# ScalarE's per-step ordering in the GRU recurrence: sigmoid reads of the gate banks, bias reseeding of PSUM, and peeling of the first round

A Trainium2 kernel in raw Bass, reviewed for correctness before it was run.

## The reference

~~~python
import numpy as np
import jax
import jax.numpy as jnp
def _softmax(x, axis=-1):
    return jax.nn.softmax(x, axis=axis)
def _gelu(x):
    return jax.nn.gelu(x, approximate=True)
def _silu(x):
    return jax.nn.silu(x)
def _sigmoid(x):
    return jax.nn.sigmoid(x)
def _layernorm(x, axis=-1, eps=1e-05):
    m = jnp.mean(x, axis=axis, keepdims=True)
    v = jnp.var(x, axis=axis, keepdims=True)
    return (x - m) / jnp.sqrt(v + eps)
def _scatter_add(tgt, idx, src, axis=0):
    return tgt.at[idx].add(src)
def _segment_sum(src, seg, n):
    return jax.ops.segment_sum(src, seg, n)
kernel_name = 'mk_cond_resid_d2_seqx_r4_56b5e0'
def setup_inputs(seed: int=0):
    np.random.seed(seed)
    _w = jnp.asarray
    def _rec_inputs():
        import jax
        import jax.numpy as jnp
        _rk = jax.random.key(seed)
        x = -0.000125 + 0.9999 * jax.random.normal(jax.random.fold_in(_rk, 1), (128, 64, 512), jnp.float32)
        _lenS = 64 - jax.random.randint(jax.random.fold_in(_rk, 7), (128,), 0, max(1, 64 // 4) + 1, jnp.int32)
        _lenS2 = 64 - jax.random.randint(jax.random.fold_in(_rk, 8), (128,), 0, max(1, 64 // 4) + 1, jnp.int32)
        cond_2048 = 0.000782532 + 0.100527 * jax.random.normal(jax.random.fold_in(_rk, 11), (128, 512), jnp.float32)
        return (x, cond_2048)
    x, cond_2048 = _rec_inputs()
    def _L0_cond_setup():
        import jax, jax.numpy as jnp
        import numpy as np
        key = jax.random.key(seed)
        k1, k2, k3 = jax.random.split(key, 3)
        B, L, D, K = (4, 1024, 512, 4)
        x = jax.random.normal(k1, (B, L, D), dtype=jnp.float32)
        w = jax.random.normal(k2, (K, 1, D), dtype=jnp.float32) * 0.1
        b = jax.random.normal(k3, (D,), dtype=jnp.float32) * 0.1
        return {'x': x, 'w': w, 'b': b}
    _L0_cond_all = _L0_cond_setup()
    _L0_cond_in = {k: v for k, v in _L0_cond_all.items() if k in ('b',)}
    del _L0_cond_all
    def _L1_cond_setup():
        import jax, jax.numpy as jnp
        import numpy as np
        B, T, D = (16, 128, 512)
        key = jax.random.key(seed)
        k0, k1, k2, k3 = jax.random.split(key, 4)
        scale = 1.0 / np.sqrt(D)
        return {'initial_state': jax.random.normal(k0, (B, D), jnp.float32), 'inputs': jax.random.normal(k1, (B, T, D), jnp.float32), 'W_ih': jax.random.normal(k2, (D, 3 * D), jnp.float32) * scale, 'W_hh': jax.random.normal(k3, (D, 3 * D), jnp.float32) * scale, 'b_ih': jnp.zeros((3 * D,), jnp.float32), 'b_hh': jnp.zeros((3 * D,), jnp.float32)}
    _L1_cond_all = _L1_cond_setup()
    _L1_cond_in = {k: v for k, v in _L1_cond_all.items() if k in ('W_ih', 'W_hh', 'b_ih', 'b_hh')}
    del _L1_cond_all
    return {'x': x, 'cond_2048': cond_2048, 'L0_cond_b': _L0_cond_in['b'], 'L1_cond_W_ih': _L1_cond_in['W_ih'], 'L1_cond_W_hh': _L1_cond_in['W_hh'], 'L1_cond_b_ih': _L1_cond_in['b_ih'], 'L1_cond_b_hh': _L1_cond_in['b_hh']}
def reference(x, cond_2048, L0_cond_b, L1_cond_W_ih, L1_cond_W_hh, L1_cond_b_ih, L1_cond_b_hh):
    import jax
    import jax.numpy as jnp
    def _L0_cond_ref(x, w, b):
        import jax, jax.numpy as jnp
        import numpy as np
        K = w.shape[0]
        D = x.shape[-1]
        y = jax.lax.conv_general_dilated(x, w, window_strides=(1,), padding=[(K - 1, 0)], feature_group_count=D, dimension_numbers=('NWC', 'WIO', 'NWC'))
        return y + b
    def _L1_cond_ref(initial_state, inputs, W_ih, W_hh, b_ih, b_hh):
        import jax, jax.numpy as jnp
        import numpy as np
        B, T, D = (16, 128, 512)
        def cell(h, x):
            gi = x @ W_ih + b_ih
            gh = h @ W_hh + b_hh
            i_r, i_z, i_n = jnp.split(gi, 3, axis=-1)
            h_r, h_z, h_n = jnp.split(gh, 3, axis=-1)
            r = jax.nn.sigmoid(i_r + h_r)
            z = jax.nn.sigmoid(i_z + h_z)
            n = jnp.tanh(i_n + r * h_n)
            h_new = (1.0 - z) * n + z * h
            return (h_new, h_new)
        xs = jnp.swapaxes(inputs, 0, 1)
        _, hs = jax.lax.scan(cell, initial_state, xs)
        return jnp.swapaxes(hs, 0, 1)
    x = x + _L0_cond_ref(x, cond_2048[:, None, :], L0_cond_b)
    x = x + _L1_cond_ref(cond_2048, x, L1_cond_W_ih, L1_cond_W_hh, L1_cond_b_ih, L1_cond_b_hh)
    return x
_drawn_inputs = setup_inputs
def setup_inputs(seed=0):
    import zlib
    import numpy as np
    out = dict(_drawn_inputs(seed))
    spreads = {'L1_cond_b_ih': (0.0, 0.1), 'L1_cond_b_hh': (0.0, 0.272)}
    factors = {}
    for name, (base, spread) in spreads.items():
        noise = np.random.default_rng([zlib.crc32(name.encode()), seed]).standard_normal(out[name].shape)
        drawn = base * np.exp(spread * noise) if base else spread * noise
        out[name] = jnp.asarray(drawn.astype(out[name].dtype))
    for name, factor in factors.items():
        out[name] = (out[name] * factor).astype(out[name].dtype)
    return out
~~~

## The kernel before

This version failed with a data race:

~~~text
RaceCondition: Single-core race (core 0)
WRITE(bank0) without proper synchronization with prior op READ(bank0) which is Activation instruction #133, but this WRITE is only synchronized with Activation instructions through #129.
Prior Instruction I-617 : ACT Activation wait:S[gh_r_done]>=R[Activation_tmp_611] out=[dt.float32@r_90_set:[[512, 128], [1, 512]]] in=[dt.float32@bank0_set:[[512, 128], [1, 512]], 0, 1, 0] func=ActivationFunctionType.Sigmoid  update:S[r_ready]++1
Current Instruction I-618 : ACT Activation out=[dt.float32@bank0_set:[[512, 128], [1, 512]]] in=[dt.float32@bias_rz_83_set:[[1024, 128], [1, 512]], 0, 1, 0] func=ActivationFunctionType.Copy  update:S[bias_r_put]++1
~~~

~~~python
from contextlib import ExitStack
import concourse.bass as bass
from concourse import mybir
P = 128
F32 = mybir.dt.float32
F32R = mybir.dt.float32r
ALU = mybir.AluOpType
ACT = mybir.ActivationFunctionType
KW = 4
RING = 4
SLICE = 32
PIECE = 8
BANK = 512
def conv_residual_gru(
    nc: bass.Bass,
    x: bass.AP,
    taps: bass.AP,
    conv_b: bass.AP,
    w_ih: bass.AP,
    w_hh: bass.AP,
    b_ih: bass.AP,
    b_hh: bass.AP,
    out: bass.AP,
):
    B, T, D = x.shape
    K = taps.shape[0]
    NG = w_ih.shape[1]
    assert B == P and 2 * T == P and NG == 3 * D and D == 4 * P == BANK and K >= T and taps.shape[1] == D
    KB = D // P
    CH = D // (2 * P)
    GROUPS = P // SLICE
    PIECES = SLICE // PIECE
    NPIECE = CH * GROUPS * PIECES
    QUAD = 32
    QUADS = P // QUAD
    BPAIRS = BANK // P
    NBANK = CH * P // BPAIRS
    PBANKS = PIECE // BPAIRS
    STRIPS = P // SLICE
    def x_strip(k, q):
        c, g = k // 2, k % 2 * 2 + q // 2
        return c * 2 * P + q % 2 * P + g * SLICE
    R, Z, N = 0, D, 2 * D
    GROUP_BANKS = NBANK // (CH * GROUPS)
    GCOLS = T * 2 * SLICE
    xres = nc.dram_tensor("xres", [2, KB, B, T, 2 * SLICE], F32, kind="Internal").ap()
    top = [2048]
    def place(name, cols, dtype=F32, parts=P):
        t = nc.alloc_sbuf_tensor_at(name, [parts, cols], dtype, offset=top[0])
        top[0] += cols * KW
        return t
    x0_at = top[0]
    x_sb = [place(f"x_sb{c}", B * P) for c in range(CH)]
    x1_at = x0_at + B * P * KW
    toep1_at = top[0]
    top[0] += T * P * KW
    diag_at = top[0]
    diag = [place(f"diag{n}", PIECE * P) for n in range(2)]
    conv_bias = place("conv_bias", D)
    ident = place("ident", P + T)
    window_at = top[0]
    window = place("window", P + T, F32R)
    in_matrix = place("in_matrix", T)
    taps_at = top[0]
    taps_hi, taps_lo = (place(n, CH * P, F32R) for n in ("taps_hi", "taps_lo"))
    toep0_at = top[0]
    top[0] = toep1_at
    toep_span = place("toep_span", (toep0_at - toep1_at) // KW + T * P)
    to_toep0 = (toep0_at - toep1_at) // KW
    toep = [toep_span[:, to_toep0:to_toep0 + T * P], toep_span[:, 0:T * P]]
    stage_at = top[0]
    stages = [place("stage0", GCOLS)]
    assert top[0] <= nc.SBUF_PARTITION_SIZE_BYTES - 64
    QUARTER = B // 4
    assert QUARTER * P == GCOLS
    top[0] = x1_at + 3 * GCOLS * KW
    stages.append(place("stage1", GCOLS))
    assert top[0] == toep1_at
    top[0] = toep0_at
    stages.append(place("stage2", GCOLS))
    assert T * P // 2 == GCOLS and GROUPS == 4
    top[0] = x0_at
    kept = place("kept", GROUPS * GCOLS)
    top[0] = x0_at + (GROUPS - 1) * GCOLS * KW
    stages.append(place("stage3", GCOLS))
    assert top[0] <= x1_at
    top[0] = stage_at
    taps_sb = place("taps_sb", CH * P)
    taps_plus = place("taps_plus", CH * P)
    lag0_row = place("lag0_row", 1)
    top[0] = taps_at
    h = place("h", D)
    assert top[0] <= toep0_at
    top[0] = window_at
    x0_stored = place("x0_stored", D // 2)
    assert top[0] <= taps_at
    top[0] = toep0_at
    raw = [place(f"w_{name}_raw", KB * NG) for name in ("ih", "hh")]
    assert top[0] <= stage_at + GCOLS * KW
    top[0] = x1_at
    hi, lo = [], []
    for name in ("ih", "hh"):
        hi.append(place(f"w_{name}_hi", KB * NG, F32R))
        lo.append(place(f"w_{name}_lo", KB * NG, F32R))
    assert top[0] <= diag_at
    top[0] = diag_at
    hT_hi, hT_lo, xT_hi, xT_lo = (place(n, D, F32R) for n in ("hT_hi", "hT_lo", "xT_hi", "xT_lo"))
    x0_kept = place("x0_kept", D // 2)
    assert top[0] <= diag_at + (2 * PIECE * P + D) * KW
    top[0] = toep0_at
    bias_ih, bias_hh, bias_rz = place("bias_ih", NG), place("bias_hh", NG), place("bias_rz", N)
    xT = place("xT", D)
    x_quads1, x_quads2, xt0 = place("x_quads1", D), place("x_quads2", D), place("xt0", D)
    assert top[0] <= toep0_at + KB * NG * KW
    out_t0, out_t1 = place("out_t0", D), place("out_t1", D)
    r, z, n_gate = (place(n, D) for n in ("r", "z", "n_gate"))
    reset_h, pre_n = (place(n, D) for n in ("reset_h", "pre_n"))
    h_less_n = place("h_less_n", D)
    assert top[0] <= stage_at + GCOLS * KW
    top[0] = x0_at
    xt1, xt2, xt3 = (place(f"xt{n}", D) for n in (1, 2, 3))
    x_quads0, x_quads3 = place("x_quads0", D), place("x_quads3", D)
    out_t2, out_t3 = place("out_t2", D), place("out_t3", D)
    assert top[0] <= x0_at + GCOLS * KW
    xt = [xt0, xt1, xt2, xt3]
    x_quads = [x_quads0, x_quads1, x_quads2, x_quads3]
    out_t = [out_t0, out_t1, out_t2, out_t3]
    def stage(g):
        if g >= GROUPS:
            return kept[:, (g - GROUPS) * GCOLS:(g - GROUPS + 1) * GCOLS]
        return stages[g][:, :]
    ctx = ExitStack()
    with ctx:
        bank = [ctx.enter_context(nc.psum_tensor(f"bank{n}", [P, BANK], F32)) for n in range(8)]
        ps_r, ps_z, ps_in, ps_hn, _, ps_hT = bank[:6]
        ps_x0 = (bank[4], ps_hn)
        def sem(name):
            return ctx.enter_context(nc.semaphore(name))
        taps_loaded = sem("taps_loaded")
        lag0_row_set = sem("lag0_row_set")
        taps_plus_ready = sem("taps_plus_ready")
        taps_hi_ready = sem("taps_hi_ready")
        taps_lo_ready = sem("taps_lo_ready")
        window_ready = sem("window_ready")
        in_matrix_set = sem("in_matrix_set")
        x_loaded = [sem(f"x_loaded{c}") for c in range(CH)]
        shift_done = sem("shift_done")
        toep_even_ready = sem("toep_even_ready")
        toep_odd_ready = sem("toep_odd_ready")
        bias_loaded = sem("bias_loaded")
        diag_zeroed = sem("diag_zeroed")
        ident_set = sem("ident_set")
        diag_ready = sem("diag_ready")
        conv_done = sem("conv_done")
        stage_ready = sem("stage_ready")
        xres_stored = [sem(f"xres_stored{g}") for g in range(CH * GROUPS)]
        group0_stored = [sem(f"group0_stored{n}") for n in range(2)]
        group1_stored = [sem(f"group1_stored{n}") for n in range(2)]
        early_stored = sem("early_stored")
        raw_loaded = [sem(f"raw_loaded_{name}") for name in ("ih", "hh")]
        w_hi_ready = sem("w_hi_ready")
        w_lo_ready = sem("w_lo_ready")
        w_lo_pool_ready = sem("w_lo_pool_ready")
        h0_loaded = sem("h0_loaded")
        x0_stored_loaded = sem("x0_stored_loaded")
        x0_kept_ready = sem("x0_kept_ready")
        bias_ih_loaded = sem("bias_ih_loaded")
        bias_hh_loaded = sem("bias_hh_loaded")
        bias_rz_ready = sem("bias_rz_ready")
        xt_loaded = [sem(f"xt_loaded{n}") for n in range(RING)]
        x_quads_loaded = [sem(f"x_quads_loaded{n}") for n in range(RING)]
        xT0_done = sem("xT0_done")
        xT0_hi_ready = sem("xT0_hi_ready")
        xT0_lo_ready = sem("xT0_lo_ready")
        xT_ready = sem("xT_ready")
        xT_hi_ready = sem("xT_hi_ready")
        xT_lo_ready = sem("xT_lo_ready")
        hT_done = sem("hT_done")
        hT_hi_ready = sem("hT_hi_ready")
        hT_lo_ready = sem("hT_lo_ready")
        gi_done = sem("gi_done")
        gh_r_done = sem("gh_r_done")
        gh_n_done = sem("gh_n_done")
        gh_z_done = sem("gh_z_done")
        first_bias_added = sem("first_bias_added")
        bias_r_put, bias_z_put, bias_in_put, bias_hn_put = (sem(f"bias_{g}_put") for g in ("r", "z", "in", "hn"))
        r_ready = sem("r_ready")
        reset_h_ready = sem("reset_h_ready")
        pre_n_ready = sem("pre_n_ready")
        n_ready = sem("n_ready")
        h_less_n_ready = sem("h_less_n_ready")
        z_ready = sem("z_ready")
        z_part_ready = sem("z_part_ready")
        h_ready = sem("h_ready")
        out_ready = sem("out_ready")
        out_stored = [sem(f"out_stored{n}") for n in range(RING)]
        ROUNDS = T // RING
        assert T % RING == 0 and ROUNDS >= 3
        def rounds(eng, peel_first, body):
            if peel_first:
                for u in range(RING):
                    body(0, u)
            with eng.Fori(1 if peel_first else 0, ROUNDS - 1) as i:
                for u in range(RING):
                    body(i, u)
            for u in range(RING):
                body(ROUNDS - 1, u)
        def first(i, u):
            return not isinstance(i, bass.RuntimeValue) and i == 0 and u == 0
        def last(i, u):
            return not isinstance(i, bass.RuntimeValue) and i == ROUNDS - 1 and u == RING - 1
        def split_order(which):
            parts = [(k, g) for k in range(KB) for g in (R, Z, N)] if which == 0 else \
                    [(k, g) for g in (R, N, Z) for k in range(KB)]
            return [(k, g, slice(k * NG + g, k * NG + g + D)) for k, g in parts]
        def on_pool(which, k, g):
            return (k > 0 and g == N) if which == 0 else (k >= 2 and g == Z)
        def number(which, k, g):
            parts = [(w, kk, gg) for w in range(which + 1) for kk, gg, _ in split_order(w)]
            parts = parts[:parts.index((which, k, g)) + 1]
            return sum(on_pool(*part) == on_pool(which, k, g) for part in parts)
        LOW_DVE, LOW_POOL = number(1, 1, Z), number(1, KB - 1, Z)
        def low_weights(eng, which, cols):
            return eng.tensor_tensor(lo[which][:, cols], raw[which][:, cols],
                                     hi[which][:, cols].bitcast(F32), ALU.subtract)
        block = ctx.enter_context(nc.Block())
        def to_toeplitz(copy, u):
            first = toep_span[:, u * PIECE:(u + 1) * PIECE]
            both = bass.AP(first.tensor, first.offset,
                           [first.ap[0], [to_toep0, CH], [T * PIECE, P // PIECE], [1, PIECE]])
            return copy(both, bank[u % 8][:, 0:CH * P].rearrange("p (c n i) -> p c n i", c=CH, i=PIECE),
                        in_matrix[:, u:u + 1])
        def load_taps(eng, half):
            for_both = taps[K - T:K, :].rearrange("s (c h i) -> s h c i", c=CH, h=2)[:, half]
            eng.dma_start(taps_sb[half * T:(half + 1) * T, :].rearrange("s (c i) -> s c i", c=CH),
                          for_both).then_inc(taps_loaded, 16)
        def store_times(eng, g, u0, u1, done):
            columns = slice(u0 * 2 * SLICE, u1 * 2 * SLICE)
            eng.dma_start(xres[g % 2, g // 2, :, u0:u1, :].rearrange("b u e -> b (u e)"),
                         stage(g)[:, columns]).then_inc(done, 16)
        late_groups = range(GROUPS, CH * GROUPS)
        @block.sync
        def _(sp):
            def load_x(c, b0, b1):
                for half in range(2):
                    ch = (2 * c + half) * P
                    sp.dma_start(
                        x_sb[c][half * T:(half + 1) * T, b0 * P:b1 * P].rearrange("s (b i) -> s b i", i=P),
                        x[b0:b1, :, ch:ch + P].rearrange("b s i -> s b i"),
                    ).then_inc(x_loaded[c], 16)
            def store_group(g):
                sp.wait_ge(stage_ready, (g + 1) * GROUP_BANKS)
                sp.dma_start(xres[g % 2, g // 2].rearrange("b u e -> b (u e)"), stage(g)).then_inc(xres_stored[g], 16)
            load_taps(sp, 0)
            load_x(0, 0, B)
            load_x(1, 0, 3 * QUARTER)
            sp.wait_ge(stage_ready, GROUP_BANKS)
            store_times(sp, 0, 0, T // 2, group0_stored[0])
            sp.wait_ge(stage_ready, 2 * GROUP_BANKS)
            for n in range(2):
                store_times(sp, 1, n * T // 2, (n + 1) * T // 2, group1_stored[n])
            for n in range(2):
                sp.wait_ge(group1_stored[n], 16)
                load_x(1, 3 * QUARTER + n * QUARTER // 2, 3 * QUARTER + (n + 1) * QUARTER // 2)
            store_group(2)
            store_times(sp, 0, T // 2, T, group0_stored[1])
            store_group(3)
            sp.wait_ge(diag_ready, NPIECE // CH)
            sp.wait_ge(xres_stored[2], 16)
            def load_weights(which, w):
                for k in range(KB):
                    for q in range(STRIPS):
                        row = k * P + q * SLICE if which else x_strip(k, q)
                        sp.dma_start(raw[which][q * SLICE:(q + 1) * SLICE, k * NG:(k + 1) * NG],
                                     w[row:row + SLICE, :]).then_inc(raw_loaded[which], 16)
            load_weights(0, w_ih)
            def load_xt(u, back):
                for g in range(2):
                    sp.dma_start(
                        xt[u][:, :].rearrange("b (k g e) -> b g k e", k=KB, g=2)[:, g],
                        xres[g, :, :, bass.ds(back, 1), :].rearrange("k b o e -> b k (o e)"),
                    ).then_inc(xt_loaded[u], 16)
            def load_x_quads(u, back):
                for q in range(QUADS):
                    g, e = q // 2, q % 2 * SLICE
                    sp.dma_start(
                        x_quads[u][q * QUAD:(q + 1) * QUAD, :].rearrange("p (w a) -> p w a", a=SLICE),
                        xres[g, :, :, bass.ds(back, 1), e:e + SLICE].rearrange("k (Q p) o a -> p (k Q) (o a)", Q=QUADS),
                    ).then_inc(x_quads_loaded[u], 16)
            sp.dma_start(h[:, :], taps).then_inc(h0_loaded, 16)
            sp.wait_ge(xres_stored[3], 16)
            for n in range(2):
                sp.wait_ge(group0_stored[n], 16)
            for g in range(2):
                sp.dma_start(x0_stored[:, :].rearrange("b (k g e) -> b g k e", g=2, e=2 * SLICE)[:, g],
                             xres[g, 0:KB // CH, :, T - 1, :].rearrange("k b e -> b k e")).then_inc(x0_stored_loaded, 16)
            load_weights(1, w_hh)
            sp.wait_ge(w_lo_ready, number(0, KB - 1, Z))
            sp.wait_ge(w_lo_pool_ready, number(0, KB - 1, N))
            sp.dma_start(bias_ih[:, :], b_ih.partition_broadcast(P)).then_inc(bias_ih_loaded, 16)
            sp.wait_ge(early_stored, 16 * len(late_groups))
            load_x_quads(1, T - 2)
            sp.dma_start(bias_hh[:, :], b_hh.partition_broadcast(P)).then_inc(bias_hh_loaded, 16)
            load_xt(0, T - 1)
            load_x_quads(2, T - 3)
            for g in late_groups[:2]:
                store_times(sp, g, 0, T - RING, xres_stored[g])
            sp.wait_ge(xres_stored[GROUPS], 16)
            sp.wait_ge(x0_kept_ready, 1)
            load_x_quads(3, T - 4)
            for t in (1, 2, 3):
                load_xt(t, T - 1 - t)
            for g in late_groups[2:]:
                store_times(sp, g, 0, T - RING, xres_stored[g])
            for g in late_groups[1:]:
                sp.wait_ge(xres_stored[g], 16)
            def step(i, u):
                sp.wait_ge(out_ready, i * RING + u + 1)
                t = i * RING + u
                sp.dma_start(out[:, bass.ds(t, 1), :].rearrange("b o d -> b (o d)"),
                             out_t[u][:, :]).then_inc(out_stored[u], 16)
                if isinstance(i, bass.RuntimeValue) or i < ROUNDS - 1:
                    load_xt(u, T - 1 - RING - u - i * RING)
                    load_x_quads(u, T - 1 - RING - u - i * RING)
            rounds(sp, False, step)
            for u in range(RING):
                sp.wait_ge(out_stored[u], 16 * ROUNDS)
        @block.gpsimd
        def _(pool):
            def ones_where(out, base, pattern):
                return nc.gpsimd.affine_select(out=out, in_=out, compare_op=ALU.not_equal, fill=1.0, base=base,
                                               pattern=pattern, channel_multiplier=1)
            nc.gpsimd.memset(lag0_row[:, :], 0.0).then_inc(lag0_row_set, 1)
            for n in range(2):
                pool.wait_ge(lag0_row_set, n + 1)
                ones_where(lag0_row[:, :], 1 - (n + 1) * T, [[0, 1]]).then_inc(lag0_row_set, 1)
            nc.gpsimd.memset(ident[:, :], 0.0).then_inc(ident_set, 1)
            pool.wait_ge(ident_set, 1)
            ones_where(ident[:, :], 0, [[-1, P + T]]).then_inc(ident_set, 1)
            nc.gpsimd.memset(in_matrix[:, :], 1.0).then_inc(in_matrix_set, 1)
            pool.wait_ge(in_matrix_set, 1)
            nc.gpsimd.affine_select(out=in_matrix[0:T, :], in_=in_matrix[0:T, :], compare_op=ALU.is_ge, fill=0.0,
                                    base=T - 1, pattern=[[-1, T]], channel_multiplier=-1).then_inc(in_matrix_set, 1)
            pool.wait_ge(in_matrix_set, 2)
            for n in range(2):
                nc.gpsimd.memset(diag[n][:, :], 0.0).then_inc(diag_zeroed, 1)
            for which in range(2):
                for n, (k, g, cols) in enumerate(split_order(which)):
                    if on_pool(which, k, g):
                        pool.wait_ge(w_hi_ready, which * KB * 3 + n + 1)
                        low_weights(nc.gpsimd, which, cols).then_inc(w_lo_pool_ready, 1)
            pool.wait_ge(bias_ih_loaded, 16)
            pool.wait_ge(bias_hh_loaded, 16)
            pool.wait_ge(w_lo_pool_ready, LOW_POOL)
            pool.wait_ge(w_lo_ready, number(0, KB - 1, Z))
            for g in (R, Z):
                nc.gpsimd.tensor_tensor(bias_rz[:, g:g + D], bias_ih[:, g:g + D], bias_hh[:, g:g + D],
                                        ALU.add).then_inc(bias_rz_ready, 1)
        @block.scalar
        def _(act):
            load_taps(act, 1)
            act.dma_start(conv_bias[:, :], conv_b.partition_broadcast(P)).then_inc(bias_loaded, 16)
            act.wait_ge(ident_set, 2)
            nc.scalar.activation(window[:, :], ident[:, :], ACT.Copy).then_inc(window_ready, 1)
            act.wait_ge(taps_plus_ready, CH)
            nc.scalar.activation(taps_hi[:, :], taps_plus[:, :], ACT.Copy).then_inc(taps_hi_ready, 1)
            act.wait_ge(in_matrix_set, 2)
            for u in range(0, T, 2):
                act.wait_ge(shift_done, u + 1)
                to_toeplitz(lambda o, i, m: nc.scalar.activation(o, i, ACT.Identity, scale=m),
                            u).then_inc(toep_even_ready, 1)
            act.wait_ge(diag_zeroed, 2)
            for p in range(NPIECE):
                c, i0 = p // (NPIECE // CH), p % (NPIECE // CH) * PIECE
                if p == 0:
                    act.wait_ge(toep_even_ready, T // 2)
                    act.wait_ge(toep_odd_ready, T // 2)
                if p >= 2:
                    act.wait_ge(conv_done, (p - 1) * PBANKS)
                for half in range(2):
                    rows = slice(half * T, (half + 1) * T)
                    m = nc.scalar.activation(
                        diag[p % 2][rows, :].rearrange("s (i h u) -> s i h u", i=PIECE, h=2)[:, :, half, :],
                        toep[c][rows, i0 * T:(i0 + PIECE) * T].rearrange("s (u i) -> s i u", u=T), ACT.Copy)
                m.then_inc(diag_ready, 1)
            def x0_hi(half):
                cols = slice(half * D // 2, (half + 1) * D // 2)
                act.wait_ge(xT0_done, half + 1)
                nc.scalar.activation(xT_hi[:, cols], ps_x0[half][:, 0:D // 2], ACT.Copy).then_inc(xT0_hi_ready, 1)
            act.wait_ge(conv_done, NBANK)
            x0_hi(0)
            for which in range(2):
                act.wait_ge(raw_loaded[which], 16 * KB * STRIPS)
                for n, (k, g, cols) in enumerate(split_order(which)):
                    nc.scalar.activation(hi[which][:, cols], raw[which][:, cols], ACT.Copy).then_inc(w_hi_ready, 1)
                    if which == 0 and n == 2:
                        act.wait_ge(stage_ready, NBANK)
                        for late in late_groups:
                            store_times(act, late, T - RING, T, early_stored)
                    if which == 0 and n == 4:
                        x0_hi(1)
                    if which == 0 and n == 6:
                        act.wait_ge(hT_done, 1)
                        nc.scalar.activation(hT_hi[:, :], ps_hT[:, :], ACT.Copy).then_inc(hT_hi_ready, 1)
            def put_bias(psum, bias, done):
                nc.scalar.activation(psum[:, :], bias, ACT.Copy).then_inc(done, 1)
            def step(i, u):
                t = i * RING + u
                if not last(i, u):
                    act.wait_ge(gi_done, t + 1)
                    act.wait_ge(xT_ready, t + 1)
                    nc.scalar.activation(xT_hi[:, :], xT[:, :], ACT.Copy).then_inc(xT_hi_ready, 1)
                act.wait_ge(gh_r_done, t + 1)
                if first(i, u):
                    act.wait_ge(first_bias_added, 2)
                nc.scalar.activation(r[:, :], ps_r[:, :], ACT.Sigmoid).then_inc(r_ready, 1)
                if not last(i, u):
                    put_bias(ps_r, bias_rz[:, R:R + D], bias_r_put)
                act.wait_ge(pre_n_ready, t + 1)
                nc.scalar.activation(n_gate[:, :], pre_n[:, :], ACT.Tanh).then_inc(n_ready, 1)
                if not last(i, u):
                    put_bias(ps_in, bias_ih[:, N:NG], bias_in_put)
                act.wait_ge(gh_z_done, t + 1)
                if first(i, u):
                    act.wait_ge(first_bias_added, 4)
                nc.scalar.activation(z[:, :], ps_z[:, :], ACT.Sigmoid).then_inc(z_ready, 1)
                if not last(i, u):
                    put_bias(ps_z, bias_rz[:, Z:Z + D], bias_z_put)
                    put_bias(ps_hn, bias_hh[:, N:NG], bias_hn_put)
                    act.wait_ge(hT_done, t + 2)
                    nc.scalar.activation(hT_hi[:, :], ps_hT[:, :], ACT.Copy).then_inc(hT_hi_ready, 1)
            rounds(act, False, step)
        @block.vector
        def _(dve):
            dve.wait_ge(taps_loaded, 16 * 2)
            dve.wait_ge(lag0_row_set, 3)
            for c in range(CH):
                nc.vector.tensor_scalar(taps_plus[:, (1 - c) * P:(2 - c) * P], taps_sb[:, c * P:(c + 1) * P],
                                        lag0_row[:, 0:1], None, ALU.add).then_inc(taps_plus_ready, 1)
            dve.wait_ge(taps_hi_ready, 1)
            nc.vector.tensor_tensor(taps_lo[:, :], taps_plus[:, :], taps_hi[:, :].bitcast(F32),
                                    ALU.subtract).then_inc(taps_lo_ready, 1)
            dve.wait_ge(in_matrix_set, 2)
            for u in range(1, T, 2):
                dve.wait_ge(shift_done, u + 1)
                to_toeplitz(lambda o, i, m: nc.vector.tensor_scalar(o, i, m, None, ALU.mult),
                            u).then_inc(toep_odd_ready, 1)
            dve.wait_ge(bias_loaded, 16)
            def low_part(lo_out, full, hi_in, hi_ready, lo_ready, count):
                dve.wait_ge(hi_ready, count)
                nc.vector.tensor_tensor(lo_out[:, :], full[:, :], hi_in[:, :].bitcast(F32),
                                        ALU.subtract).then_inc(lo_ready, 1)
            for m in range(NBANK):
                g, i0 = m // GROUP_BANKS, m % GROUP_BANKS * BPAIRS
                c = g // GROUPS
                dve.wait_ge(conv_done, m + 1)
                if i0 == 0 and g == GROUPS - 1:
                    dve.wait_ge(conv_done, (g + 1) * GROUP_BANKS)
                if i0 == 0 and g == CH * GROUPS - 1:
                    dve.wait_ge(xres_stored[GROUPS - 1], 16)
                i1 = (g % GROUPS) * SLICE + i0
                bias = conv_bias[:, c * 2 * P:(c + 1) * 2 * P].rearrange("b (h i) -> b i h", h=2)
                nc.vector.tensor_tensor(
                    stage(g).rearrange("b (u h i) -> b i h u", h=2, i=SLICE)[:, i0:i0 + BPAIRS],
                    bank[m % 8][:, :].rearrange("b (i h u) -> b i h u", i=BPAIRS, h=2),
                    bias[:, i1:i1 + BPAIRS, :].unsqueeze(3).to_broadcast([P, BPAIRS, 2, T]),
                    ALU.add,
                ).then_inc(stage_ready, 1)
            dve.wait_ge(stage_ready, NBANK)
            nc.vector.tensor_copy(
                x0_kept[:, :].rearrange("b (g e) -> b g e", g=GROUPS),
                kept[:, :].rearrange("b (g u e) -> b g u e", g=GROUPS, u=T)[:, :, T - 1, :],
            ).then_inc(x0_kept_ready, 1)
            def x0_lo(half):
                cols = slice(half * D // 2, (half + 1) * D // 2)
                dve.wait_ge(xT0_hi_ready, half + 1)
                nc.vector.tensor_tensor(xT_lo[:, cols], ps_x0[half][:, 0:D // 2], xT_hi[:, cols].bitcast(F32),
                                        ALU.subtract).then_inc(xT0_lo_ready, 1)
            x0_lo(0)
            for which in range(2):
                for n, (k, g, cols) in enumerate(split_order(which)):
                    if not on_pool(which, k, g):
                        dve.wait_ge(w_hi_ready, which * KB * 3 + n + 1)
                        low_weights(nc.vector, which, cols).then_inc(w_lo_ready, 1)
                    if which == 0 and n == 4:
                        x0_lo(1)
                    if which == 0 and n == 8:
                        low_part(hT_lo, ps_hT, hT_hi, hT_hi_ready, hT_lo_ready, 1)
            def step(i, u):
                t = i * RING + u
                if not last(i, u):
                    nxt = (u + 1) % RING
                    dve.wait_ge(x_quads_loaded[nxt], 16 * QUADS * (i + 1))
                    if not first(i, u):
                        dve.wait_ge(xT_lo_ready, t)
                    nc.vector.transpose(xT[:, :], x_quads[nxt][:, :]).then_inc(xT_ready, 1)
                if first(i, u):
                    dve.wait_ge(bias_ih_loaded, 16)
                    dve.wait_ge(w_lo_pool_ready, LOW_POOL)
                    dve.wait_ge(gi_done, 1)
                    add_first_bias(ps_in, bias_ih[:, N:NG])
                if not last(i, u):
                    low_part(xT_lo, xT, xT_hi, xT_hi_ready, xT_lo_ready, t + 1)
                if first(i, u):
                    dve.wait_ge(bias_rz_ready, 1)
                    dve.wait_ge(gh_r_done, 1)
                    add_first_bias(ps_r, bias_rz[:, R:R + D])
                    dve.wait_ge(gh_n_done, 1)
                    add_first_bias(ps_hn, bias_hh[:, N:NG])
                    dve.wait_ge(first_bias_added, 3)
                dve.wait_ge(gh_n_done, t + 1)
                dve.wait_ge(r_ready, t + 1)
                nc.vector.tensor_tensor(reset_h[:, :], ps_hn[:, :], r[:, :], ALU.mult).then_inc(reset_h_ready, 1)
                dve.wait_ge(reset_h_ready, t + 1)
                nc.vector.tensor_tensor(pre_n[:, :], ps_in[:, :], reset_h[:, :], ALU.add).then_inc(pre_n_ready, 1)
                if first(i, u):
                    dve.wait_ge(bias_rz_ready, 2)
                    dve.wait_ge(gh_z_done, 1)
                    add_first_bias(ps_z, bias_rz[:, Z:Z + D])
                dve.wait_ge(n_ready, t + 1)
                nc.vector.tensor_tensor(h_less_n[:, :], h[:, :], n_gate[:, :],
                                        ALU.subtract).then_inc(h_less_n_ready, 1)
                dve.wait_ge(h_less_n_ready, t + 1)
                dve.wait_ge(z_ready, t + 1)
                nc.vector.tensor_tensor(h_less_n[:, :], z[:, :], h_less_n[:, :], ALU.mult).then_inc(z_part_ready, 1)
                dve.wait_ge(z_part_ready, t + 1)
                nc.vector.tensor_tensor(h[:, :], n_gate[:, :], h_less_n[:, :], ALU.add).then_inc(h_ready, 1)
                dve.wait_ge(h_ready, t + 1)
                dve.wait_ge(xt_loaded[u], 32 * (i + 1))
                if isinstance(i, bass.RuntimeValue) or i > 0:
                    dve.wait_ge(out_stored[u], 16 * i)
                for c in range(CH):
                    m = nc.vector.tensor_tensor(
                        out_t[u][:, c * 2 * P:(c + 1) * 2 * P].rearrange("b (h g i) -> b h g i", h=2, g=GROUPS),
                        xt[u][:, c * 2 * P:(c + 1) * 2 * P].rearrange("b (g h i) -> b h g i", h=2, g=GROUPS),
                        h[:, c * 2 * P:(c + 1) * 2 * P].rearrange("b (h g i) -> b h g i", h=2, g=GROUPS),
                        ALU.add)
                m.then_inc(out_ready, 1)
                if not last(i, u):
                    low_part(hT_lo, ps_hT, hT_hi, hT_hi_ready, hT_lo_ready, t + 2)
            def add_first_bias(psum, bias):
                nc.vector.tensor_tensor(psum[:, :], psum[:, :], bias, ALU.add).then_inc(first_bias_added, 1)
            dve.wait_ge(h0_loaded, 16)
            dve.wait_ge(w_lo_ready, LOW_DVE)
            rounds(dve, True, step)
        @block.tensor
        def _(pe):
            pe.wait_ge(window_ready, 1)
            pe.wait_ge(taps_lo_ready, 1)
            for u in range(T):
                if u >= 8:
                    pe.wait_ge(toep_odd_ready if u % 2 else toep_even_ready, (u - 8) // 2 + 1)
                for part in (taps_hi, taps_lo):
                    for c in range(CH):
                        mm = nc.tensor.matmul(bank[u % 8][:, c * P:(c + 1) * P], window[:, u:u + P],
                                              part[:, c * P:(c + 1) * P],
                                              start=part is taps_hi and c == 0,
                                              stop=part is taps_lo and c == CH - 1, skip_group_check=True)
                mm.then_inc(shift_done, 1)
            pe.wait_ge(toep_even_ready, T // 2)
            pe.wait_ge(toep_odd_ready, T // 2)
            for p in range(NPIECE):
                c, i0 = p // (NPIECE // CH), p % (NPIECE // CH) * PIECE
                if i0 == 0:
                    pe.wait_ge(x_loaded[c], 16 * 2 * (3 if c else 1))
                pe.wait_ge(diag_ready, p + 1)
                for j in range(PIECE):
                    m = (p * PIECE + j) // BPAIRS
                    if j % BPAIRS == 0 and m >= 8:
                        pe.wait_ge(stage_ready, m - 7)
                    mm = nc.tensor.matmul(
                        bank[m % 8][:, j % BPAIRS * P:(j % BPAIRS + 1) * P],
                        x_sb[c][:, :].rearrange("s (b i) -> s i b", b=B)[:, i0 + j, :],
                        diag[p % 2][:, j * P:(j + 1) * P], start=True, stop=True)
                    if j % BPAIRS == BPAIRS - 1:
                        mm.then_inc(conv_done, 1)
            def transpose(psum, done, block_of):
                for k in range(KB):
                    mm = nc.tensor.transpose(psum[:, k * P:(k + 1) * P], block_of(k), ident[:, 0:P])
                mm.then_inc(done, 1)
            def h_block(k):
                return h[:, k * P:(k + 1) * P]
            def block_product(psum, part_hi, part_lo, which, gate, k, start, stop):
                rows = slice(k * P, (k + 1) * P)
                cols = slice(k * NG + gate, k * NG + gate + D)
                for n, (a, w) in enumerate(((part_hi, hi), (part_hi, lo), (part_lo, hi))):
                    mm = nc.tensor.matmul(psum[:, :], a[:, rows], w[which][:, cols],
                                          start=start and n == 0, stop=stop and n == 2, skip_group_check=True)
                return mm
            def product(psum, part_hi, part_lo, which, gate, start, stop):
                for k in range(KB):
                    mm = block_product(psum, part_hi, part_lo, which, gate, k,
                                       start and k == 0, stop and k == KB - 1)
                return mm
            def x_product(psum, gate, stop):
                return product(psum, xT_hi, xT_lo, 0, gate, False, stop)
            def h_product(psum, gate, start):
                return product(psum, hT_hi, hT_lo, 1, gate, start, True)
            def low_weights_ready(which, k, gate):
                pe.wait_ge(w_lo_pool_ready if on_pool(which, k, gate) else w_lo_ready, number(which, k, gate))
            def transpose_x0(half, x0):
                for k in range(KB // 2):
                    mm = nc.tensor.transpose(ps_x0[half][:, k * P:(k + 1) * P], x0[:, k * P:(k + 1) * P], ident[:, 0:P])
                mm.then_inc(xT0_done, 1)
            pe.wait_ge(ident_set, 2)
            pe.wait_ge(x0_stored_loaded, 32)
            pe.wait_ge(stage_ready, NBANK - 3)
            transpose_x0(0, x0_stored)
            pe.wait_ge(h0_loaded, 16)
            pe.wait_ge(stage_ready, NBANK - 2)
            transpose(ps_hT, hT_done, h_block)
            pe.wait_ge(stage_ready, NBANK)
            pe.wait_ge(x0_kept_ready, 1)
            transpose_x0(1, x0_kept)
            for k in range(KB):
                pe.wait_ge(xT0_lo_ready, k // 2 + 1)
                for psum, gate, stop in ((ps_r, R, False), (ps_z, Z, False), (ps_in, N, True)):
                    low_weights_ready(0, k, gate)
                    mm = block_product(psum, xT_hi, xT_lo, 0, gate, k, k == 0, stop and k == KB - 1)
            mm.then_inc(gi_done, 1)
            def weights_ready(i, u, gate):
                if first(i, u):
                    for k in range(KB):
                        low_weights_ready(1, k, gate)
            def step(i, u):
                t = i * RING + u
                pe.wait_ge(hT_lo_ready, t + 1)
                weights_ready(i, u, R)
                h_product(ps_r, R, False).then_inc(gh_r_done, 1)
                weights_ready(i, u, N)
                if not first(i, u):
                    pe.wait_ge(bias_hn_put, t)
                h_product(ps_hn, N, first(i, u)).then_inc(gh_n_done, 1)
                weights_ready(i, u, Z)
                h_product(ps_z, Z, False).then_inc(gh_z_done, 1)
                if not last(i, u):
                    pe.wait_ge(xT_lo_ready, t + 1)
                    pe.wait_ge(bias_r_put, t + 1)
                    x_product(ps_r, R, False)
                    pe.wait_ge(bias_in_put, t + 1)
                    x_product(ps_in, N, True)
                    pe.wait_ge(h_ready, t + 1)
                    transpose(ps_hT, hT_done, h_block)
                    pe.wait_ge(bias_z_put, t + 1)
                    x_product(ps_z, Z, False).then_inc(gi_done, 1)
            rounds(pe, True, step)
_INS = ["x", "cond_2048", "L0_cond_b", "L1_cond_W_ih", "L1_cond_W_hh", "L1_cond_b_ih", "L1_cond_b_hh"]
_OUTS = [((128, 64, 512), "float32")]
def kernel(**inputs):
    import numpy as _np
    import concourse.bacc as _bacc
    from concourse import mybir as _mybir
    from concourse.bass_utils import run_bass_kernel_spmd as _run
    nc = _bacc.Bacc("TRN2", target_bir_lowering=False, num_devices=1, dynamic_dma_scratch_size=1024)
    arrays, args = {}, []
    for name in _INS:
        a = _np.ascontiguousarray(inputs[name])
        arrays[f"in_{name}_dram"] = a
        args.append(nc.dram_tensor(f"in_{name}_dram", a.shape, _mybir.dt.from_np(a.dtype), kind="ExternalInput").ap())
    for i, (shape, dtype) in enumerate(_OUTS):
        dt = _mybir.dt.from_np(_np.dtype(dtype))
        args.append(nc.dram_tensor(f"out_{i}_dram", shape, dt, kind="ExternalOutput").ap())
    conv_residual_gru(nc, *args)
    r = _run(nc, [arrays], core_ids=[0])
    return r.results[0]["out_0_dram"]
~~~

## The change

The recurrence keeps its gate sums in fixed PSUM banks. ScalarE applies each gate's activation, then writes the next step's bias into the bank so that the matmuls can accumulate onto it with `start=False`. The change makes ScalarE wait for its own sigmoid to complete before it overwrites `ps_r` or `ps_z`. It also peels ScalarE's first round, as the Vector and Tensor programs already do, so that the step-0 waits on `first_bias_added` are emitted.

~~~diff
--- before.py
+++ after.py
@@ -414,8 +414,9 @@
                 if first(i, u):
                     act.wait_ge(first_bias_added, 2)
                 nc.scalar.activation(r[:, :], ps_r[:, :], ACT.Sigmoid).then_inc(r_ready, 1)
                 if not last(i, u):
+                    act.wait_ge(r_ready, t + 1)
                     put_bias(ps_r, bias_rz[:, R:R + D], bias_r_put)
                 act.wait_ge(pre_n_ready, t + 1)
                 nc.scalar.activation(n_gate[:, :], pre_n[:, :], ACT.Tanh).then_inc(n_ready, 1)
                 if not last(i, u):
@@ -424,13 +425,14 @@
                 if first(i, u):
                     act.wait_ge(first_bias_added, 4)
                 nc.scalar.activation(z[:, :], ps_z[:, :], ACT.Sigmoid).then_inc(z_ready, 1)
                 if not last(i, u):
+                    act.wait_ge(z_ready, t + 1)
                     put_bias(ps_z, bias_rz[:, Z:Z + D], bias_z_put)
                     put_bias(ps_hn, bias_hh[:, N:NG], bias_hn_put)
                     act.wait_ge(hT_done, t + 2)
                     nc.scalar.activation(hT_hi[:, :], ps_hT[:, :], ACT.Copy).then_inc(hT_hi_ready, 1)
-            rounds(act, False, step)
+            rounds(act, True, step)
         @block.vector
         def _(dve):
             dve.wait_ge(taps_loaded, 16 * 2)
             dve.wait_ge(lag0_row_set, 3)
~~~

## The check

The check is the build for the chip, then a run in the instruction-level simulator with its race detector on. The run must end, and the outputs must be finite and agree with the reference within bounds. The ways it can end:

A. it passes
B. a data race: two accesses to the same memory (SBUF, PSUM or DRAM) that nothing orders, a PSUM bank conflict among them
C. a semaphore race: a wait that different increments can meet, or an increment or clear that is not ordered with a wait and can change what the wait sees
D. deadlock or hang: instructions wait on each other for ever, whether the build finds the cycle, the simulator stops, or the run times out
E. NaN or inf turns up in an output or on the way
F. wrong values: finite, but they differ from the reference by more than the check allows
G. a read of memory that was never written or still holds another tile's data, or an access out of bounds
H. the build refuses the kernel: no space, an operand or instruction that the hardware rules do not allow, or a check of the builder such as low-precision accumulation
I. the chip stops the program with an error

## The review, before the run

**The reported race.** The count of ScalarE instructions before the loop is 125 activations plus 6 DMAs. Number 133 is therefore the step-0 sigmoid, so the setup before it ran clean. The message also shows that the detector does not treat program order on one engine as synchronization, so every same-engine reuse needs a semaphore chain.

**`ps_r` and `ps_z`.** `act.wait_ge(r_ready, t + 1)` follows the only increment of `r_ready` for that step, and `z_ready` has the same form. PE's earlier writes are covered by `gh_r_done` and `gh_z_done`. PE's next writes wait on `bias_r_put, t + 1` and `bias_z_put, t + 1`.

**`ps_in` and `ps_hn`.** These banks got no new wait, so they deserve suspicion. Their readers are on VectorE. `pre_n_ready, t + 1` comes from the add that reads `ps_in`, and that add waited for `reset_h_ready`, so the `ps_hn` read is finished too. PE's write to `ps_hn` precedes `gh_z_done`, which ScalarE has waited for. PE returns only after `bias_in_put, t + 1` or `bias_hn_put, t`.

**Peeling.** Inside `Fori` the index is a `RuntimeValue`, so `first(i, u)` is false there. With `rounds(act, True, step)` the trips are 0, 1..14 and 15, which is 64 steps. Step 0 now waits for `first_bias_added` 2 before the r sigmoid and 4 before the z sigmoid. VectorE's increments come in the order in, r, hn, z, so those values are right. The same waits order ScalarE's bias reads after Pool's `bias_rz` and after both bias DMAs.

**Deadlock at step 0.** VectorE's `ps_r` add needs `xT_hi_ready` 1, which ScalarE issues before the new wait. The `ps_z` add needs `r_ready` 1 and `gh_z_done` 1. PE reaches `gh_z_done` without any bias put. `n_ready` is produced before ScalarE waits for 4. No cycle appears.

**Later steps.**
- `hT_done, t + 2` needs `h_ready, t + 1`, which needs n and z. Both precede that wait on ScalarE.
- `gi_done` starts at 1 and gains one per step, matching `t + 1`.
- The last step skips the puts and the waits on them on every engine.

**SBUF reuse in the loop.**
- `r`: the old reader is released by `pre_n_ready`.
- `n_gate`, `z`: released by `hT_done`, which follows `h_ready`.
- `xT_hi`: released by `gi_done, t + 1`. `xT`: by `xT_lo_ready, t`.
- `hT_hi`, `hT_lo`: PE's reads precede the transpose behind `hT_done`.
- `h`: PE's transpose is ordered through `hT_hi_ready`.
- `h_less_n` overlays `raw_hh` block k=2 Z, which Pool reads. VectorE waits for `w_lo_pool_ready, LOW_POOL` = 3 + 2 = 5 first.
- `out_t2`, `out_t3` overlay group 4's staging. The `xt_loaded` DMAs were issued after `xres_stored[GROUPS]` and `early_stored`.

**Ring counts.** `x_quads` takes 4 DMAs per load, so 64 per round. Slot 0 is first loaded in step 0 for use at step 3, which matches `16 * QUADS * (i + 1)`. `xt` takes 32 per round. The last load at i=14 reads index 3-u, which is in bounds.

**PSUM accumulation.** `ps_r`, `ps_z` and `ps_in` open with `start` at k=0 over the whole bank. `ps_hn` opens with `start` in step 0. The Trainium skill's PSUM page says ScalarE writes leave the written-bits alone and that a later matmul without the first flag adds where they are set. The nonzero bias seed is therefore kept, since no later `start` touches those banks.

**Values.** The reversed time index, `x_strip` row order, 32x32 block transpose and output permutation agree. `n + z*(h - n)` matches the cell. The hi/lo products keep three of the four terms.

**Build.** Nothing new beyond register-valued waits of a kind already present.

**Least trusted place:** `put_bias(ps_hn, ...)`, because its safety is entirely transitive, through `pre_n_ready`. The detector's "through #129" matches a transitive clock: ScalarE learned of #129 through VectorE's wait on `w_hi_ready`. That closes the doubt.

Chances: A 86%, B 6%, C 1%, D 2%, E 1%, F 2%, G 1%, H 1%, I 0%.

Forecast: A.

## The result

The version passed the check. It also gave the right result on a Trainium2 chip.

## Why

**What the earlier run shows.** The earlier version stopped because the bias copy into bank0 was ordered only after Activation #129, while the sigmoid that read bank0 was #133. Setup on ScalarE is 125 activations and 6 DMAs. If both kinds are counted from 1, #131 is the last weight split, #132 is the `xT_hi` copy, and #133 is the step-0 sigmoid. #129 is then the 22nd weight split, which is the last one VectorE waits for, through `w_hi_ready`. ScalarE's wait on `xT_ready` carries that knowledge back to it. So the detector follows semaphores transitively, but it gave ScalarE no credit for issuing the copy after the sigmoid.

**`ps_r` and `ps_z`.** `act.wait_ge(r_ready, t + 1)` and `act.wait_ge(z_ready, t + 1)` wait on increments attached to the sigmoids. Each semaphore rises once per step, so `t + 1` names the current step. Waiting for `t` would be met by the previous step and leave the race in place. Dropping the z wait would leave the same pattern on `ps_z`. Neither variant was run. PE comes back to these banks only after `bias_r_put, t + 1` and `bias_z_put, t + 1`.

**`ps_in` and `ps_hn`.** VectorE reads these banks, so ScalarE needs no wait on itself. `act.wait_ge(pre_n_ready, t + 1)` covers the read of `ps_in`. It also covers the read of `ps_hn`, because VectorE waits for `reset_h_ready, t + 1` before the add. PE's product into `ps_hn` comes before the one that raises `gh_z_done`, and ScalarE has waited for that. Putting the `ps_hn` bias before the `pre_n_ready` wait could overwrite a bank that VectorE has still to read (not run).

**The peeled first round.** `first(i, u)` is false for any `RuntimeValue`. With `rounds(act, False, step)` the loop began at 0, so neither wait on `first_bias_added` was ever emitted on ScalarE. Nothing else made the step-0 sigmoids wait for VectorE's first bias additions to `ps_r` and `ps_z`. With `True`, the rounds are 0, 1 to 14 and 15, which is 64 steps, and the waits appear in step 0.

The thresholds fit VectorE's order of additions: in, r, hn, z. The r sigmoid needs 2 and the z sigmoid needs 4. Had the r sigmoid waited for 4, step 0 would lock. On ScalarE that wait stands before the sigmoid that raises `r_ready`. On VectorE, `dve.wait_ge(r_ready, t + 1)` stands before `add_first_bias(ps_z, ...)`, which makes the fourth increment (not run).

These waits also order ScalarE's first bias reads. VectorE waits for `bias_rz_ready` 2 before its fourth addition and for 1 before its second.

**Accumulating onto a bias.** Each gate bank had a full-width group opened with `start`, and no later `start` touches it. The Trainium skill's page "PSUM — Partial Sum Buffer" says that ScalarE writes do not change the written-bits and that a later matmul adds where they are set. The seeds are therefore kept. A `start` in a later product would drop the bias (not run).

**What is not settled.** The change has three parts, and no run leaves out just one of them; the earlier run lacks all three. The earlier run stopped at its first report, so it shows only the r race. That the z wait and the peeling were needed rests on reading the code. The numerical margin is not shown.

## On a chip

A race-free simulator pass does not by itself show that real PSUM keeps a ScalarE-written bias seed under later matmuls with `start=False`; the Trainium skill's PSUM page supports it where the written-bits are already set, as they are here, and otherwise allows only a seed of 0. The right result on the chip agrees. One right chip run does not show that every timing is safe. That rests on the semaphore chains in the code.

## The review in hindsight

The forecast was right. The deciding step was to give the two unguarded copies as much attention as the two guarded ones: "`pre_n_ready, t + 1` comes from the add that reads `ps_in`, and that add waited for `reset_h_ready`, so the `ps_hn` read is finished too." Together with #129 read as knowledge passed through VectorE, this gave grounds to expect the detector to accept a transitive chain. The count 2 against 4 for `first_bias_added` closed the peeled round.

Two statements were too broad. "The last step skips the puts and the waits on them on every engine" is not so: PE's last step still runs `pe.wait_ge(bias_hn_put, t)` with t = 63. Steps 0 to 62 supply 63 puts, so the wait is met. The clause "every same-engine reuse needs a semaphore chain" also goes past the message, which concerns ScalarE. PE's matmuls accumulate into one bank with no semaphore between them, and the version passes. Neither slip touched the outcome.

## What to carry to other kernels

When a race report names two instructions on one engine, look for every other place where that engine overwrites what it has just read, and check which are already ordered through another engine's semaphore. When a first-iteration guard depends on a Python value, check that the loop helper really passes that value on every engine; where the guard, like `first(i, u)` here, is false for any `RuntimeValue`, the guarded waits vanish without an error. Check wait thresholds in a peeled step against the order in which the increments are made, since one that is too high can close a cycle.
